# A change to a kernel

A Trainium2 kernel in raw Bass. Each change is traced through the code before it is run; then its result is given, and at the end why.

## The inputs

The reference program's inputs, by name, type and shape:

~~~text
x: float32 [32, 128, 128]
ctx_1024: float32 [32, 77, 128]
L0_xattn_Wq1: float32 [128, 128]
L0_xattn_Wkv1: float32 [128, 256]
L0_xattn_Wo1: float32 [128, 128]
L0_xattn_bo1: float32 [128]
L0_xattn_Wq2: float32 [128, 128]
L0_xattn_Wkv2: float32 [128, 256]
L0_xattn_Wo2: float32 [128, 128]
L0_xattn_bo2: float32 [128]
L0_xattn_Wff1: float32 [128, 1024]
L0_xattn_bff1: float32 [1024]
L0_xattn_Wff2: float32 [512, 128]
L0_xattn_bff2: float32 [128]
L0_xattn_ln1_s: float32 [128]
L0_xattn_ln1_b: float32 [128]
L0_xattn_ln2_s: float32 [128]
L0_xattn_ln2_b: float32 [128]
L0_xattn_ln3_s: float32 [128]
L0_xattn_ln3_b: float32 [128]
L1_xattn_sa_ln_g: float32 [128]
L1_xattn_sa_ln_b: float32 [128]
L1_xattn_sa_in_w: float32 [384, 128]
L1_xattn_sa_in_b: float32 [384]
L1_xattn_sa_out_w: float32 [128, 128]
L1_xattn_sa_out_b: float32 [128]
L1_xattn_ca_q_ln_g: float32 [128]
L1_xattn_ca_q_ln_b: float32 [128]
L1_xattn_ca_kv_ln_g: float32 [128]
L1_xattn_ca_kv_ln_b: float32 [128]
L1_xattn_ca_in_w: float32 [384, 128]
L1_xattn_ca_in_b: float32 [384]
L1_xattn_ca_out_w: float32 [128, 128]
L1_xattn_ca_out_b: float32 [128]
L1_xattn_moe_ln_g: float32 [128]
L1_xattn_moe_ln_b: float32 [128]
L1_xattn_router_w: float32 [8, 128]
L1_xattn_router_b: float32 [8]
L1_xattn_e_fc1_w: float32 [8, 512, 128]
L1_xattn_e_fc1_b: float32 [8, 512]
L1_xattn_e_fc2_w: float32 [8, 128, 512]
L1_xattn_e_fc2_b: float32 [8, 128]
L2_xattn_qkv_w: float32 [384, 128]
L2_xattn_sa_out_w: float32 [128, 128]
L2_xattn_sa_out_b: float32 [128]
L2_xattn_r_w1: float32 [128, 128]
L2_xattn_r_b1: float32 [128]
L2_xattn_r_w2: float32 [1, 128]
L2_xattn_r_b2: float32 [1]
L2_xattn_ca_in_w: float32 [384, 128]
L2_xattn_ca_in_b: float32 [384]
L2_xattn_ca_out_w: float32 [128, 128]
L2_xattn_ca_out_b: float32 [128]
L2_xattn_ff_w1: float32 [512, 128]
L2_xattn_ff_b1: float32 [512]
L2_xattn_ff_w2: float32 [128, 512]
L2_xattn_ff_b2: float32 [128]
L2_xattn_n1_g: float32 [128]
L2_xattn_n1_b: float32 [128]
L2_xattn_n2_g: float32 [128]
L2_xattn_n2_b: float32 [128]
L2_xattn_n3_g: float32 [128]
L2_xattn_n3_b: float32 [128]
L3_xattn_ln1_g: float32 [128]
L3_xattn_ln1_b: float32 [128]
L3_xattn_ln2_g: float32 [128]
L3_xattn_ln2_b: float32 [128]
L3_xattn_ln3_g: float32 [128]
L3_xattn_ln3_b: float32 [128]
L3_xattn_Wq_s: float32 [128, 128]
L3_xattn_Wk_s: float32 [128, 128]
L3_xattn_Wv_s: float32 [128, 128]
L3_xattn_proj_s_w: float32 [128, 128]
L3_xattn_proj_s_b: float32 [128]
L3_xattn_Wq_c: float32 [128, 128]
L3_xattn_Wk_c: float32 [128, 128]
L3_xattn_Wv_c: float32 [128, 128]
L3_xattn_proj_c_w: float32 [128, 128]
L3_xattn_proj_c_b: float32 [128]
L3_xattn_w1: float32 [128, 512]
L3_xattn_b1: float32 [512]
L3_xattn_w2: float32 [512, 128]
L3_xattn_b2: float32 [128]
~~~

## The kernel

This version passes the check below. Parts that the changes do not touch are left out, as marked.

~~~python
import concourse.bass as bass
from concourse import mybir
from contextlib import ExitStack
ALU = mybir.AluOpType
ACT = mybir.ActivationFunctionType
AX = mybir.AxisListType
F32 = mybir.dt.float32
BF16 = mybir.dt.bfloat16
U32 = mybir.dt.uint32
B, S, C, D = 32, 128, 77, 128
H, DH = 16, 8
HH = H // 2
GB = 4
NG = B // GB
T = GB * S
CT = GB * C
F = 512
NC = F // 128
# ... lines 19 to 22 left out
Q_PARTS = (0, 0, 0, 1, 1, 2)
K_PARTS = (0, 1, 2, 0, 1, 0)
ROWS = DH * len(Q_PARTS)
MROWS = 3
PHASES = []
# ... lines 28 to 31 left out
SCALE_SELF = (64 ** -0.5, DH ** -0.5, D ** -0.5, D ** -0.5)
SCALE_CROSS = (64 ** -0.5, DH ** -0.5, DH ** -0.5, D ** -0.5)
# ... lines 34 to 53 left out
grows(ATT, q_psum=1, k_psum=1, v_psum=1, q_copied=2, k_copied=2, q_resid=1, k_resid=1, q_mid=1, k_mid=1,
      q_low=1, k_low=1, q_stacked0=96, k_stacked0=96, q_stacked1=96, k_stacked1=96, v_ready=GB, sums_done=GB,
      s_psum=4 * GB, max_read=4 * GB, m_split=3 * GB, m_parts=GB, mT_psum=GB, mT_ready=GB,
      m_stacked0=32 * GB // 2, m_stacked1=32 * GB // 2, st_psum=4 * GB, exp_done=4 * GB,
      pv_done=GB, rec_ready=GB, att_ready=GB, o_psum=GB, x_added=GB)
# ... lines 59 to 70 left out
def count(name, phase, group=0, more=0):
# ... lines 72 to 74 left out
class Step:
    def __init__(self, phase, i, n0):
        self.phase, self.i, self.n0, self.b = phase, i, n0, n0 % GB
        self.chained = PHASES[phase][0] == "self"
    def batch(self, off=0):
        if self.i is not None:
            return self.phase, self.i * (2 * GB) + (self.n0 + off)
        n = self.n0 + off
        return (self.phase, n) if n < B or not self.chained else (self.phase + 1, n - B)
    def group(self, off=0):
        if self.i is not None:
            return self.phase, self.i * 2 + (self.n0 // GB + off)
        g = self.n0 // GB + off
        return (self.phase, g) if g < NG or not self.chained else (self.phase + 1, g - NG)
    def pairs(self, off=0):
        phase, n = self.batch(off)
        return phase, n // 2 if self.i is None else self.i * GB + (self.n0 + off) // 2
    def ctx_pair(self):
        return self.group(2)[1] // 2 if self.i is None else self.i + (self.n0 // GB + 2) // 2
    def has(self, off):
        return self.i is not None or (0 <= self.n0 + off and (self.n0 + off < B or self.chained))
    def has_group(self, off):
        return self.i is not None or (0 <= self.n0 // GB + off and (self.n0 // GB + off < NG or self.chained))
    def feeds(self, n):
        return self.i is None and not self.chained and self.n0 == n
    def routes_blocks(self):
        return self.i is None and self.n0 == 2 - 2 * GB and PHASES[self.phase] == ("self", 2)
# ... lines 102 to 121 left out
def wait(eng, sem, value):
    if not isinstance(value, int):
        assert value.min_val >= 0, (sem, value.min_val)
    if not (isinstance(value, int) and value <= 0):
        eng.wait_ge(sem, value)
# ... lines 127 to 129 left out
def xattn_kernel(nc, x, ctx_in, weights, cols, rows, tiles, out):
    with ExitStack() as stack:
# ... lines 132 to 135 left out
        X = sb("X", [S, B, D])
# ... lines 137 to 142 left out
        EPS4 = sb("EPS4", [128, GB])
        NHALF = sb("NHALF", [128, GB])
# ... lines 145 to 150 left out
        XT = sb("XT", [128, 2, T])
        CST = sb("CST", [C, GB, 6])
        CMV = sb("CMV", [C, GB, 2])
        CVE = sb("CVE", [C, GB])
        CRSTD = sb("CRSTD", [C, GB])
        CX = sb("CX", [C, 2, GB, D])
        CXT = sb("CXT", [128, 2, CT])
# ... lines 158 to 161 left out
        QS = sb("QS", [128, 2, HH, T], BF16)
# ... lines 163 to 165 left out
        XB = sb("XB", [S, 2, GB, D])
# ... lines 167 to 169 left out
        MT = sb("MT", [2 * MROWS * HH, 2, S], BF16)
# ... lines 171 to 190 left out
        O_BANK, M_BANK = psum("OB"), psum("MB")
        A_BANK = [psum("A0"), psum("A1")]
        sem = {name: stack.enter_context(nc.semaphore(name))
               for name in [*GROWS, *CTX_NORM, *ONCE, "x_loaded", "rest_loaded", "w_loaded0", "w_loaded1", "w_loaded2", "w_loaded3",
                            "params_loaded", "consts_set", "stacks_set", "pt_cleared", "consts_copied", "stored", "passed"]}
        def at(name, phase, group=0, more=0):
            return sem[name], count(name, phase, group, more)
        def col(name, k=0):
            c = COLS[name][0] + k
            return COL[:, c:c + 1]
# ... lines 201 to 204 left out
        def att_w(phase, k):
            kind, layer = PHASES[phase]
            at0 = LAYER_AT[layer] + (ATT_COLS if kind == "cross" else 0) + k * D
            return W[:, at0:at0 + D]
# ... lines 209 to 211 left out
        def x_done(phase, group):
            if phase < 0:
                return sem["x_loaded" if isinstance(group, int) and group <= 2 else "rest_loaded"], 16
# ... lines 215 to 217 left out
        def is_cross(phase):
            return PHASES[phase][0] == "cross"
        def nk(phase):
            return S if PHASES[phase][0] == "self" else C
# ... lines 222 to 225 left out
        def normed_ctx(phase):
            return PHASES[phase] == ("cross", 1)
        block = stack.enter_context(nc.Block())
        @block.sync
        def _(sp):
            sp.dma_start(X[:, 0:2 * GB, :], x[0:2 * GB].rearrange("b s d -> s b d")).then_inc(sem["x_loaded"], 16)
# ... lines 232 to 234 left out
            for layer in range(4):
                a, z = LAYER_AT[layer], LAYER_AT[layer + 1]
                sp.dma_start(W[:, a:z], weights[:, a:z]).then_inc(sem[f"w_loaded{layer}"], 16)
                if layer == 0:
                    sp.dma_start(X[:, 2 * GB:, :], x[2 * GB:].rearrange("b s d -> s b d")).then_inc(sem["rest_loaded"], 16)
            sp.wait_ge(sem["stacks_set"], 5)
            def stack_parts(done, src, dst, parts, width, hh, par):
                for r, part in enumerate(parts):
                    sp.dma_start(dst[64 * hh + DH * r:64 * hh + DH * (r + 1), par, :, 0:width],
                                 src[64 * hh:64 * hh + 64, part, 0:width]).then_inc(done, 16)
            def attention(st):
                par = st.n0 // GB % 2
                if st.b == 1 and st.has_group(2) and is_cross(st.group(2)[0]):
                    phase, g = st.group(2)
                    wait(sp, *at("cT_psum", phase, g - 1))
                    sp.dma_start(CX[:, par, :, :], ctx_in[bass.ds(g * GB, GB)].rearrange("b s d -> s b d"))\
                      .then_inc(sem[f"c_loaded{par}"], 16)
                if st.b == 3 and st.has_group(2):
# ... lines 253 to 256 left out
                    stack_parts(sem["q_stacked0"], QP, QS, Q_PARTS, T, 0, par)
                    wait(sp, *at("k_low", phase2, g2 + 1))
                    stack_parts(sem["k_stacked0"], KP, KS, K_PARTS, GB * nk(phase2), 0, par)
                if st.b == 0 and st.has_group(1):
                    phase, g = st.group(1)
                    wait_alone(sp, *at("st_psum", phase, g - 1), sem["passed"])
                    stack_parts(sem["q_stacked1"], QP, QS, Q_PARTS, T, 1, 1 - par)
                if st.b == 1 and st.has_group(1):
                    phase, g = st.group(1)
                    stack_parts(sem["k_stacked1"], KP, KS, K_PARTS, GB * nk(phase), 1, 1 - par)
            def store(phase):
                def emit(g, par, first, last):
                    wait(sp, *x_done(phase, g + 1))
                    sp.dma_start(out[bass.ds(g * GB, GB)].rearrange("b s d -> s b d") if not isinstance(g, int)
                                 else out[g * GB:(g + 1) * GB].rearrange("b s d -> s b d"),
                                 X[:, bass.ds(g * GB, GB), :] if not isinstance(g, int)
                                 else X[:, g * GB:(g + 1) * GB, :]).then_inc(sem["stored"], 16)
                feed_steps(sp, emit)
                sp.wait_ge(sem["stored"], 16 * NG)
# ... lines 276 to 282 left out
        def _(pool):
            nc.gpsimd.memset(EPS4[:, :], EPS).then_inc(sem["consts_set"], 1)
            nc.gpsimd.memset(NHALF[:, :], -0.5).then_inc(sem["consts_set"], 1)
# ... lines 286 to 292 left out
            def rstd(phase, g):
                wait(pool, *at("x_moments", phase, g + 1))
                wait(pool, *at("x_normed", phase, g))
                nc.gpsimd.tensor_tensor(VE[:, :], MV[:, :, 1], EPS4[:, :], ALU.add).then_inc(sem["x_eps"], 1)
                wait(pool, *at("x_eps", phase, g + 1))
                nc.gpsimd.tensor_tensor(RSTD[:, :], VE[:, :], NHALF[:, :], ALU.pow).then_inc(sem["x_rstd"], 1)
            def add_out_bias(phase, g, par, bias):
# ... lines 300 to 302 left out
                nc.gpsimd.tensor_tensor(
                    XB[:, par, :, :], X[:, bass.ds(g * GB, GB), :] if not isinstance(g, int) else X[:, g * GB:(g + 1) * GB, :],
                    bias.unsqueeze(1).to_broadcast([S, GB, D]), ALU.add).then_inc(sem["xb_ready"], 1)
            def attention(st):
                par = st.n0 // GB % 2
                if st.has(1):
                    phase, n = st.batch(1)
                    p1 = (st.n0 + 1) % 2
                    wait(pool, *at("max_read", phase, 0, 4 * (n + 1)))
                    wait_alone(pool, *at("mT_psum", phase, 0, n - 1), sem["passed"])
                    negm = NEGM[:, p1, :].rearrange("p (a h) -> p a h", a=2)
                    mr = MR[:, :].rearrange("p (a h) -> p a h", a=2)
                    nc.gpsimd.tensor_copy(MP[:, p1, :, 0, :], negm).then_inc(sem["m_split"], 1)
                    wait(pool, *at("m_split", phase, 0, 3 * n + 1))
                    nc.gpsimd.tensor_tensor(mr, negm, MP[:, p1, :, 0, :], ALU.subtract).then_inc(sem["m_split"], 1)
                    wait_alone(pool, *at("m_split", phase, 0, 3 * n + 2), sem["passed"])
                    nc.gpsimd.tensor_copy(MP[:, p1, :, 1, :], mr).then_inc(sem["m_split"], 1)
                    wait(pool, *at("m_split", phase, 0, 3 * n + 3))
                    nc.gpsimd.tensor_tensor(MP[:, p1, :, 2, :], mr, MP[:, p1, :, 1, :], ALU.subtract)\
                      .then_inc(sem["m_parts"], 1)
                if st.b == 1 and st.has_group(2):
                    phase, g = st.group(2)
                    rstd(phase, g)
                    if normed_ctx(phase):
                        pool.wait_ge(sem["c_moments"], GB * (g + 1))
                        wait(pool, sem["c_normed"], GB * g)
                        nc.gpsimd.tensor_tensor(CVE[:, :], CMV[:, :, 1], EPS4[0:C, :], ALU.add).then_inc(sem["c_eps"], 1)
                        pool.wait_ge(sem["c_eps"], g + 1)
                        nc.gpsimd.tensor_tensor(CRSTD[:, :], CVE[:, :], NHALF[0:C, :], ALU.pow).then_inc(sem["c_rstd"], 1)
                if st.feeds(B - 3):
                    rstd(st.phase + 1, 0)
                if st.feeds(B) and PHASES[st.phase + 1][0] == "moe":
                    gates(st.phase + 1, 0)
                if st.b == 2 and st.has_group(2):
                    phase, g = st.group(2)
                    for f, p, w, c in ((QF, QP, T, "q"), (KF, KP, GB * nk(phase), "k")):
                        wait(pool, *at(f"{c}_copied", phase, g + 1))
                        nc.gpsimd.tensor_tensor(f[:, 0:w], f[:, 0:w], p[:, 0, 0:w], ALU.subtract)\
                          .then_inc(sem[f"{c}_resid"], 1)
                if st.b == 3 and st.has_group(2):
                    phase, g = st.group(2)
                    for f, p, w, c in ((QF, QP, T, "q"), (KF, KP, GB * nk(phase), "k")):
                        wait(pool, *at(f"{c}_mid", phase, g + 1))
                        nc.gpsimd.tensor_tensor(p[:, 2, 0:w], f[:, 0:w], p[:, 1, 0:w], ALU.subtract)\
                          .then_inc(sem[f"{c}_low"], 1)
                if st.phase and not st.n0 and st.i is None:
                    wait(pool, *x_done(st.phase - 1, NG))
                if st.b == 1 and st.has_group(0):
                    phase, g = st.group(0)
                    add_out_bias(phase, g, par, row(f"bo{PHASES[phase][1]}{letter(phase)}"))
            def gates(phase, g):
                wait(pool, *at("top_diff", phase, g + 1))
                wait(pool, *at("gate_steps", phase, g))
                nc.gpsimd.tensor_tensor(GATE[:, 1, :], EULER[:, :], GATE[:, 0, :], ALU.pow).then_inc(sem["top_exp"], 1)
            def feed(phase):
                kind, layer = PHASES[phase]
                wait(pool, *x_done(phase - 1, NG))
                def emit(g, par, first, last):
                    if not last:
                        rstd(phase, g + 1)
                    if kind != "moe":
# ... lines 364 to 375 left out
        def _(dve):
            nc.vector.memset(V32[:, :, :, :, :], 0.0).then_inc(sem["stacks_set"], 1)
            for par in range(2):
                nc.vector.memset(KS[:, par, :, :], 1.0).then_inc(sem["stacks_set"], 1)
                nc.vector.memset(QS[:, par, :, :], 0.0).then_inc(sem["stacks_set"], 1)
# ... lines 381 to 386 left out
            def xs(g, b=None):
                if b is None:
                    return X[:, g * GB:(g + 1) * GB, :] if isinstance(g, int) else X[:, bass.ds(g * GB, GB), :]
# ... lines 390 to 399 left out
            def normalise(phase, g):
                wait(dve, *at("x_rstd", phase, g + 1))
                wait(dve, *at("xT_psum", phase, g))
                for b in range(GB):
                    nc.vector.tensor_scalar(XN[:, b:b + 1, :], xs(g, b), MV[:, b, 0:1], RSTD[:, b:b + 1],
                                            ALU.subtract, ALU.mult).then_inc(sem["x_normed"], 1)
            def ctx_moments(phase, g, pair, par):
                dve.wait_ge(*at(f"c_loaded{par}", phase, 0, 16 * (pair + 1)))
                wait(dve, sem["c_rstd"], g)
                for b in range(GB):
                    nc.vector.bn_stats(CST[:, b, :], CX[:, par, b, :]).then_inc(sem["c_stats"], 1)
                for b in range(GB):
                    wait_alone(dve, sem["c_stats"], GB * g + b + 1, sem["passed"])
                    nc.vector.bn_aggr(CMV[:, b, :], CST[:, b, :]).then_inc(sem["c_moments"], 1)
# ... lines 414 to 416 left out
            def block_router(phase):
                n = [0]
                def done(ins):
                    n[0] += 1
                    ins.then_inc(sem["mask_steps"], 1)
                    dve.wait_ge(sem["mask_steps"], n[0])
                dve.wait_ge(*at("k_psum", phase, 1))
                done(nc.vector.tensor_reduce(KM[:, :], A_BANK[0][:, 0:S].rearrange("p (a t) -> p a t", a=2), AX.X, ALU.add))
                done(nc.vector.tensor_scalar(KMEAN[:, :], KM[:, :], 1.0 / 64, None, ALU.mult))
                dve.wait_ge(sem["mask_psum"], 2)
                done(nc.vector.tensor_scalar(RL[:, 0, :], A_BANK[0][:, 0:2], col("r2"), None, ALU.add))
                dve.wait_ge(sem["mask_exp"], 1)
                done(nc.vector.tensor_scalar(RL[:, 2, :], RL[:, 1, :], 1.0, None, ALU.add))
                done(nc.vector.reciprocal(RL[:, 3, :], RL[:, 2, :]))
                done(nc.vector.tensor_scalar(RL[:, 4, :], RL[:, 3, :], 0.5, None, ALU.is_gt))
                done(nc.vector.tensor_copy(KQ[0:64, :], RL[0:64, 4, 0:1]))
                done(nc.vector.tensor_copy(KQ[64:128, :], RL[64:128, 4, 1:2]))
                done(nc.vector.tensor_scalar(RL[:, 5, :], RL[:, 4, :], KQ[:, 0:1], None, ALU.mult))
                done(nc.vector.tensor_scalar(RL[:, 2, :], RL[:, 5, :], 1.0, -HIDE, ALU.subtract, ALU.mult))
                for m, name in ((2, "causal"), (3, "causalT")):
                    for j in range(2):
                        done(nc.vector.tensor_scalar(MASK[:, m, 64 * j:64 * j + 64], tile(name)[:, 64 * j:64 * j + 64],
                                                     RL[:, 2, j:j + 1], None, ALU.add))
            def route(phase, g, par):
                wait(dve, *at("lg_psum", phase, g + 1))
                rb = COL[:, COLS["router"][0]:COLS["router"][0] + E].unsqueeze(1).to_broadcast([S, GB, E])
                nc.vector.tensor_tensor(LG[:, :, :], A_BANK[1][:, 0:GB * E].rearrange("p (b e) -> p b e", b=GB), rb, ALU.add)\
                  .then_inc(sem["lg_ready"], 1)
                wait_alone(dve, *at("lg_ready", phase, g + 1), sem["passed"])
                for b in range(GB):
                    nc.vector.max(TOPV[:, b, :], LG[:, b, :]).then_inc(sem["top_vals"], 1)
                for b in range(GB):
                    wait_alone(dve, *at("top_vals", phase, g, b + 1), sem["passed"])
                    nc.vector.max_index(TOPI[:, b, :], TOPV[:, b, :], LG[:, b, :]).then_inc(sem["top_idx"], 1)
                wait(dve, *at("top_exp", phase, g))
                nc.vector.tensor_tensor(GATE[:, 0, :], TOPV[:, :, 1], TOPV[:, :, 0], ALU.subtract).then_inc(sem["top_diff"], 1)
                wait(dve, *at("top_idx", phase, g + 1))
                nc.vector.tensor_copy(IDX[:, :, :], TOPI[:, :, 0:2]).then_inc(sem["gate_steps"], 1)
                wait(dve, *at("top_exp", phase, g + 1))
                nc.vector.tensor_scalar(GATE[:, 2, :], GATE[:, 1, :], 1.0, None, ALU.add).then_inc(sem["gate_steps"], 1)
                wait(dve, *at("gate_steps", phase, g, 2))
                nc.vector.reciprocal(GATE[:, 3, :], GATE[:, 2, :]).then_inc(sem["gate_steps"], 1)
                wait(dve, *at("gate_steps", phase, g, 3))
                nc.vector.tensor_tensor(GATE[:, 4, :], GATE[:, 1, :], GATE[:, 3, :], ALU.mult).then_inc(sem["gate_steps"], 1)
                wait(dve, *at("gate_steps", phase, g, 4))
                iota = COL[:, COLS["iota"][0]:COLS["iota"][0] + E]
                for b in range(GB):
                    nc.vector.tensor_scalar(ONE1[:, b, :], iota, IDX[:, b, 0:1], GATE[:, 3, b:b + 1],
                                            ALU.is_equal, ALU.mult).then_inc(sem["coef_one"], 1)
                    nc.vector.tensor_scalar(ONE2[:, b, :], iota, IDX[:, b, 1:2], GATE[:, 4, b:b + 1],
                                            ALU.is_equal, ALU.mult).then_inc(sem["coef_one"], 1)
                wait(dve, *at("coef_one", phase, g + 1))
                nc.vector.tensor_tensor(COEF[:, par, :, :], ONE1[:, :, :], ONE2[:, :, :], ALU.add)\
                  .then_inc(sem["coef_ready"], 1)
            def route_sum(phase, g, par):
                wait(dve, *at("coefT_psum", phase, g + 1))
                nc.vector.tensor_copy(COEFT[:, :], A_BANK[1][0:E, :]).then_inc(sem["coefT_ready"], 1)
                wait(dve, *at("b2_psum", phase, g + 1))
                nc.vector.tensor_tensor(XB[:, par, :, :], A_BANK[1][:, :].rearrange("p (b d) -> p b d", b=GB), xs(g), ALU.add)\
                  .then_inc(sem["acc_ready"], 1)
            def attention(st):
                par = st.n0 // GB % 2
                def row_max(u):
                    phase, n = st.batch(2)
                    keys, p2 = nk(phase), st.n0 % 2
                    if u == 0:
                        wait(dve, *at("m_parts", phase, 0, n - 1))
                    wait(dve, *at("s_psum", phase, 0, 4 * n + u + 1))
                    nc.vector.tensor_reduce(NEGM[:, p2, 4 * u:4 * u + 4],
                                            S_BANK[u % 2][:, 0:4 * keys].rearrange("p (h k) -> p h k", h=4),
                                            AX.X, ALU.max, negate=True).then_inc(sem["max_read"], 1)
                if st.has(2):
# ... lines 489 to 494 stand in the diff
                    phase, g = st.group(2)
                    keys = nk(phase)
                    for f, p, w, c in ((QF, QP, T, "q"), (KF, KP, GB * keys, "k")):
                        wait(dve, *at(f"{c}_resid", phase, g + 1))
                        nc.vector.tensor_copy(p[:, 1, 0:w], f[:, 0:w]).then_inc(sem[f"{c}_mid"], 1)
                if st.b == 2 and st.has_group(2) and normed_ctx(st.group(2)[0]):
                    _, g = st.group(2)
                    dve.wait_ge(sem["c_rstd"], g + 1)
# ... lines 503 to 516 stand in the diff
                    nc.vector.reciprocal(REC[:, :], O_BANK[:, 0:S]).then_inc(sem["rec_ready"], 1)
                if st.feeds(B - 3):
                    moments(st.phase + 1, 0)
                if st.feeds(B - 2):
                    normalise(st.phase + 1, 0)
                if st.has(-1):
                    phase, n = st.batch(-1)
                    wait(dve, *at("pv_done", phase, 0, n + 1))
                    wait(dve, *at("rec_ready", phase, 0, n + 1))
# ... lines 526 to 538 stand in the diff
                    wait(dve, *at("v_psum", phase, g + 1))
                    wait(dve, *at("pv_done", phase, g - 1))
                    vb = A_BANK[0 if is_cross(phase) else 1][0:keys, :].rearrange("p (c r e) -> p c r e", r=4, e=DH)
                    v32 = v_columns(keys, 1 - par)
                    if biased(phase):
                        bias = row(f"bv{PHASES[phase][1]}{letter(phase)}")[0:keys, :]\
                            .rearrange("p (c r e) -> p c r e", r=4, e=DH)
                        for b in range(GB):
                            nc.vector.tensor_tensor(v32[:, 4 * b:4 * b + 4], vb[:, 4 * b:4 * b + 4], bias, ALU.add)\
                              .then_inc(sem["v_ready"], 1)
                    else:
# ... lines 550 to 567 stand in the diff
            def feed(phase):
                kind, layer = PHASES[phase]
                def mix(g, e, par):
                    wait(dve, *at("y_psum", phase, g, e + 1))
                    wait(dve, *at("acc_ready", phase, g + 1))
                    bank = (O_BANK, M_BANK)[e % 2]
                    for b in range(GB):
                        if e:
                            wait(dve, *at("y_read", phase, g, GB * (e - 1) + b + 1))
                        nc.vector.scalar_tensor_tensor(
                            xs(g, b) if e == E - 1 else XB[:, par, b:b + 1, :],
                            bank[:, b * D:(b + 1) * D].unsqueeze(1), COEF[:, par, b, e:e + 1], XB[:, par, b:b + 1, :],
                            ALU.mult, ALU.add).then_inc(sem["y_read"], 1)
                def emit_moe(g, par, first, last):
                    for e in range(E):
                        if e == 1 and not last:
                            moments(phase, g + 1)
                        if e == 2 and not last:
                            normalise(phase, g + 1)
                        if e == 4 and not last:
                            route(phase, g + 1, 1 - par)
# ... lines 589 to 598 left out
                def finish(g, par):
                    wait(dve, *at("y_psum", phase, g + 1))
                    wait(dve, *at("xb_ready", phase, g + 1))
                    nc.vector.tensor_tensor(xs(g), (O_BANK, M_BANK)[par][:, :].rearrange("p (b d) -> p b d", b=GB),
                                            XB[:, par, :, :], ALU.add).then_inc(sem["y_read"], 1)
                def emit(g, par, first, last):
                    if last:
                        lead_in(attention, phase, 0)
                    if kind == "geglu":
# ... lines 608 to 610 left out
                        for c in range(NC):
                            wait(dve, *at("fc1_psum", phase, g, c + 1))
                            wait(dve, *at("gate_done", phase, g, c + 1))
                            nc.vector.scalar_tensor_tensor(
                                PT[:, par, 4 * c:4 * c + 4, :].rearrange("p h s -> p (h s)"), S_BANK[c % 2][:, :], col("h0", c),
                                GL[:, c % 2, :], ALU.add, ALU.mult).then_inc(sem["hid_done"], 1)
                            if c == 0 and not last:
                                moments(phase, g + 1)
                            if c == 2 and not last:
                                normalise(phase, g + 1)
                    elif not last:
                        moments(phase, g + 1)
                        normalise(phase, g + 1)
# ... lines 624 to 631 left out
                feed_steps(dve, emit_moe if kind == "moe" else emit)
# ... lines 633 to 638 left out
        def _(act):
            act.wait_ge(sem["params_loaded"], 48)
            def turned(phase, g, par):
                k = f"{PHASES[phase][1]}{letter(phase)}"
                wait(act, *at("xT_psum", phase, g + 1))
                if PHASES[phase][0] in ATT:
                    wait(act, *at("v_psum", phase, g - 1))
                else:
                    wait(act, *at("y_psum", phase, g - 1))
                nc.scalar.activation(XT[:, par, :], A_BANK[0][:, :], ACT.Identity, bias=col("b" + k), scale=col("g" + k))\
# ... lines 649 to 654 stand in the diff
                    scale = (SCALE_CROSS if is_cross(phase) else SCALE_SELF)[PHASES[phase][1]]
                    if u == 0:
                        wait(act, *at("pv_done", phase, 0, n - 1))
                        if is_cross(phase):
                            act.wait_ge(sem["pt_cleared"], 2 * PHASES[phase][1] + 1 + (st.n0 % B > 0))
                    wait(act, *at("st_psum", phase, 0, 4 * n + u + 1))
                    nc.scalar.activation(PT[0:keys, st.n0 % 2, 4 * u:4 * u + 4, :].rearrange("p h s -> p (h s)"),
                                         T_BANK[u % 2][0:keys, :], ACT.Exp, scale=scale).then_inc(sem["exp_done"], 1)
                if st.has(0):
                    exps(0)
# ... lines 665 to 680 stand in the diff
                        if c == "k" and st.routes_blocks():
                            act.wait_ge(sem["mask_steps"], 1)
                        bias = col(f"b{c}{PHASES[phase][1]}{letter(phase)}") if biased(phase) else 0.0
                        nc.scalar.activation(f[:, 0:w], bank[:, 0:w], ACT.Identity, bias=bias).then_inc(sem[f"{c}_copied"], 1)
                        nc.scalar.activation(p[:, 0, 0:w], bank[:, 0:w], ACT.Identity, bias=bias).then_inc(sem[f"{c}_copied"], 1)
                    if st.routes_blocks():
                        act.wait_ge(sem["mask_psum"], 1)
# ... lines 688 to 708 stand in the diff
                kind, layer = PHASES[phase]
                func = {"geglu": ACT.Gelu_apprx_sigmoid, "moe": ACT.Gelu}.get(kind, ACT.Relu if layer == 2 else ACT.Gelu)
                wait(act, *at("pv_done", phase))
                def hidden(g, e, par):
                    unit = e if kind == "moe" else 0
                    up = e % 2 if kind == "moe" else par
                    wait(act, *at("y_psum", phase, g, unit - 1))
                    for c in range(NC):
                        wait(act, *at("fc1_psum", phase, g, NC * unit + c + 1))
                        nc.scalar.activation(PT[:, up, 4 * c:4 * c + 4, :].rearrange("p h s -> p (h s)"),
                                             (T_BANK[0], S_BANK[0], T_BANK[1], S_BANK[1])[c][:, :], func,
                                             bias=col(f"h{layer}", NC * e + c)).then_inc(sem["hid_done"], 1)
                def emit(g, par, first, last):
                    if kind == "geglu":
                        for c in range(NC):
                            wait(act, *at("gate_psum", phase, g, c + 1))
                            wait(act, *at("hid_done", phase, g, c - 1))
                            nc.scalar.activation(GL[:, c % 2, :], T_BANK[c % 2][:, :], func, bias=col("h0", NC + c))\
# ... lines 727 to 729 left out
                    else:
                        for e in range(E):
                            hidden(g, e, par)
                            if e == 2 and not last:
                                turned(phase, g + 1, 1 - par)
                            if last and 1 <= e <= len(LEAD_IN):
                                lead_in(attention, phase, e - 1)
                    if kind != "moe" and not last:
                        turned(phase, g + 1, 1 - par)
                    if kind != "moe" and last:
# ... lines 740 to 747 left out
        def _(pe):
# ... lines 749 to 754 left out
            def turn(phase, g):
                wait(pe, *at("x_normed", phase, g + 1))
                for b in range(GB):
                    last = nc.tensor.transpose(A_BANK[0][:, b * S:(b + 1) * S], XN[:, b, :], ident)
                last.then_inc(sem["xT_psum"], 1)
            ff_router = COL[:, COLS["router_w"][0]:COLS["router_w"][0] + E]
            def route(phase, g, par):
                wait(pe, *at("xT_ready", phase, g + 1))
                wait(pe, *at("acc_ready", phase, g))
                for b in range(GB):
                    last = nc.tensor.matmul(A_BANK[1][:, b * E:(b + 1) * E], XT[:, par, b * S:(b + 1) * S],
                                            ff_router, start=True, stop=True, skip_group_check=True)
                last.then_inc(sem["lg_psum"], 1)
# ... lines 768 to 778 left out
            def attention(st):
# ... lines 780 to 785 left out
                def scores(u):
                    phase, n = st.batch(2)
                    keys = nk(phase)
                    hh, h0 = u // 2, 4 * (u % 2)
                    g2, b2 = (st.n0 + 2) // GB % 2, (st.n0 + 2) % GB
                    if u % 2 == 0 and b2 == 0:
                        _, g = st.group(1)
                        wait(pe, *at(f"q_stacked{hh}", phase, g + 1))
                        wait(pe, *at(f"k_stacked{hh}", phase, g + 1))
# ... lines 795 to 798 left out
                    for j in range(4):
                        last = nc.tensor.matmul(bank[:, j * keys:(j + 1) * keys],
                                                QS[64 * hh:64 * hh + ROWS, g2, h0 + j, b2 * S:(b2 + 1) * S],
                                                KS[64 * hh:64 * hh + ROWS, g2, h0 + j, b2 * keys:(b2 + 1) * keys],
                                                start=not masked(phase), stop=True, skip_group_check=True)
                    last.then_inc(sem["s_psum"], 1)
                def scores_t(u):
                    phase, n = st.batch(0)
                    keys = nk(phase)
                    hh, h0 = u // 2, 4 * (u % 2)
                    if u == 0:
                        wait(pe, *at(f"m_stacked{st.n0 % 2}", phase, 0, 32 * (st.pairs(0)[1] + 1)))
# ... lines 811 to 814 left out
                    for j in range(4):
                        last = nc.tensor.matmul(bank[0:keys, j * S:(j + 1) * S],
                                                KS[64 * hh:64 * hh + 64, par, h0 + j, st.b * keys:(st.b + 1) * keys],
                                                QS[64 * hh:64 * hh + 64, par, h0 + j, st.b * S:(st.b + 1) * S],
                                                start=not masked(phase), stop=True, skip_group_check=True)
                    last.then_inc(sem["st_psum"], 1)
                if st.i is None and PHASES[st.phase] == ("self", 2) and st.n0 == -2:
                    pe.wait_ge(sem["mask_steps"], 14)
                for u in range(2):
                    if st.has(0):
                        scores_t(u)
                    if st.has(2):
# ... lines 827 to 848 stand in the diff
                    if st.n0 == -1 and st.phase:
                        wait_alone(pe, *x_done(st.phase - 1, NG), sem["passed"])
                    nc.tensor.transpose(M_BANK[0:2 * MROWS * HH, 0:S // 2].bitcast(BF16),
                                        MP[:, (st.n0 + 1) % 2, :, :, :].rearrange("p a m h -> p (a m h)"), IDENT_B[:, :])\
                      .then_inc(sem["mT_psum"], 1)
                def probs_times(products):
                    gp, bp = (st.n0 - 1) // GB % 2, (st.n0 - 1) % GB
                    for r in range(4):
                        if r == 2 and not products and st.has(1):
                            turn_maxima()
                        for j in range(4):
                            h = 4 * j + r
                            left = V32[:, gp, bp, h, :] if products else ONES32[:, r, :]
                            bank = M_BANK[:, S:2 * S] if products else O_BANK[:, 0:S]
                            last = nc.tensor.matmul(bank[4 * DH * j:4 * DH * (j + 1), :], left,
                                                    PT[:, (st.n0 - 1) % 2, h, :],
                                                    start=r == 0, stop=r == 3, skip_group_check=True)
                    last.then_inc(sem["pv_done" if products else "sums_done"], 1)
                if st.has(-1):
                    phase, n = st.batch(-1)
                    wait(pe, *at("exp_done", phase, 0, 4 * (n + 1)))
                    wait(pe, *at("x_added", phase, 0, n))
                    probs_times(False)
                elif st.has(1):
                    turn_maxima()
                if st.b == 2 and st.has_group(2):
                    phase, g = st.group(2)
                    if is_cross(phase):
                        if normed_ctx(phase):
                            pe.wait_ge(sem["c_normed"], GB * (g + 1))
                        else:
                            pe.wait_ge(*at(f"c_loaded{par}", phase, 0, (st.ctx_pair() + 1) * 16))
# ... lines 881 to 886 stand in the diff
                    wait(pe, *(at("mT_ready", st.batch(1)[0], 0, st.batch(1)[1] + 1) if st.has(1) else at("mT_ready", st.phase, NG)))
                    probs_times(True)
                if st.b == 2 and st.has_group(2):
                    phase, g = st.group(2)
                    cross = is_cross(phase)
                    if cross:
                        wait(pe, *at("cT_ready", phase, g + 1))
                    src = CXT[:, par, :] if cross else XT[:, par, :]
                    nc.tensor.matmul(A_BANK[1 if cross else 0][:, 0:GB * nk(phase)], att_w(phase, 1), src,
                                     start=True, stop=True).then_inc(sem["k_psum"], 1)
                    if st.routes_blocks():
                        wait(pe, *at("k_copied", phase, g + 1))
                        pe.wait_ge(sem["mask_steps"], 2)
                        nc.tensor.matmul(A_BANK[0][:, 0:2], tile("rw1"), KMEAN[:, :], start=True, stop=True)\
                          .then_inc(sem["mask_psum"], 1)
                        pe.wait_ge(sem["mask_relu"], 1)
# ... lines 903 to 926 stand in the diff
            def feed(phase):
                kind, layer = PHASES[phase]
                def fc1(g, e, par):
                    unit = e if kind == "moe" else 0
                    wait(pe, *at("xT_ready", phase, g + 1))
                    for c in range(NC):
                        if kind == "geglu":
                            wait(pe, *at("gate_done", phase, g, c - 1))
                            nc.tensor.matmul(T_BANK[c % 2][:, :], ff_w(phase, F + c * 128, 128), XT[:, par, :],
                                             start=True, stop=True).then_inc(sem["gate_psum"], 1)
                            wait(pe, *at("hid_done", phase, g, c - 1))
                            nc.tensor.matmul(S_BANK[c % 2][:, :], ff_w(phase, c * 128, 128), XT[:, par, :],
                                             start=True, stop=True).then_inc(sem["fc1_psum"], 1)
                        else:
                            wait(pe, *at("hid_done", phase, g, NC * unit + c - NC + 1))
                            nc.tensor.matmul((T_BANK[0], S_BANK[0], T_BANK[1], S_BANK[1])[c][:, :],
                                             ff_w(phase, e * 2 * F + c * 128, 128), XT[:, par, :],
                                             start=True, stop=True).then_inc(sem["fc1_psum"], 1)
                def fc2(g, e, par):
                    unit = e if kind == "moe" else 0
                    up = e % 2 if kind == "moe" else par
                    first_col = (2 * F if kind == "geglu" else e * 2 * F + F)
                    wait(pe, *at("hid_done", phase, g, NC * (unit + 1)))
                    if kind == "moe":
# ... lines 951 to 953 left out
                    for b in range(GB):
                        for c in range(NC):
                            last = nc.tensor.matmul((O_BANK, M_BANK)[up][:, b * D:(b + 1) * D],
                                                    PT[:, up, 4 * c + b, :],
                                                    ff_w(phase, first_col + c * D, D), start=c == 0, stop=c == NC - 1,
                                                    skip_group_check=True)
# ... lines 960 to 964 left out
                def emit(g, par, first, last):
                    for e in range(E if kind == "moe" else 1):
                        fc1(g, e, par)
                        if not last and (kind != "moe" or e == 2):
                            wait(pe, *at("xT_ready", phase, g + 1))
# ... lines 970 to 977 left out
                        if first and not e:
                            wait(pe, *x_done(phase - 1, NG))
# ... lines 980 to 1037 left out
    for tag, bias in (("1s", L[1]("sa_in_b")), ("1q", L[1]("ca_in_b")), ("2q", L[2]("ca_in_b"))):
# ... lines 1039 to 1054 left out
    at = np.arange(128)
# ... lines 1056 to 1072 left out
~~~

## The check

Each version is built for the chip and then run in the instruction-level simulator with its race detector on. The run must end, and the outputs must be finite and agree with the reference within bounds. A version can fail by a data race, a semaphore race, a deadlock, NaN or inf, wrong values, a read of memory that it has not written, or a refusal by the build. The simulator fills memory that was never written with NaN and refuses most reads of bytes that still belong to an earlier tile. The race detector takes semaphore waits and drains, with what follows from them, as order. Queue order serves between TensorE's matmuls and transposes, except in the row-tile case below; on another engine it does not order a compute instruction's write after an earlier compute instruction's read, whatever the distance. It also counts as data races, when nothing orders them, two engines on one PSUM bank and 32-partition quadrant, reads included; two matmuls from different row tiles of one tiling mode into one bank and quadrant; and two Pool instructions in which different Q7 cores both read or both write the same 16 partitions, the cores being counted from each operand's start partition. A wait on an engine's compute instruction covers its earlier compute instructions. Most reads of SBUF or PSUM bytes last written under another tensor's name are refused, padding included.

## Change 1, to the kernel above

~~~diff
--- before.py
+++ after.py
@@ -489,6 +489,14 @@
                     row_max(0)
                 if st.has(2):
                     row_max(1)
+                if st.has(1):
+                    phase, n = st.batch(1)
+                    p1 = (st.n0 + 1) % 2
+                    wait(dve, *at("mT_psum", phase, 0, n + 1))
+                    phase, pairs = st.pairs(1)
+                    wait(dve, *at(f"m_stacked{p1}", phase, 0, 32 * pairs))
+                    nc.vector.tensor_copy(MT[:, p1, :], M_BANK[0:2 * MROWS * HH, 0:S // 2].bitcast(BF16))\
+                      .then_inc(sem["mT_ready"], 1)
                 if st.b == 1 and st.has_group(2):
                     moments(*st.group(2))
                 if st.b == 3 and st.has_group(2):
@@ -503,14 +511,6 @@
                     for b in range(GB):
                         nc.vector.tensor_scalar(CX[:, par, b, :], CX[:, par, b, :], CMV[:, b, 0:1], CRSTD[:, b:b + 1],
                                                 ALU.subtract, ALU.mult).then_inc(sem["c_normed"], 1)
-                if st.has(1):
-                    phase, n = st.batch(1)
-                    p1 = (st.n0 + 1) % 2
-                    wait(dve, *at("mT_psum", phase, 0, n + 1))
-                    phase, pairs = st.pairs(1)
-                    wait(dve, *at(f"m_stacked{p1}", phase, 0, 32 * pairs))
-                    nc.vector.tensor_copy(MT[:, p1, :], M_BANK[0:2 * MROWS * HH, 0:S // 2].bitcast(BF16))\
-                      .then_inc(sem["mT_ready"], 1)
                 if st.has(-1):
                     phase, n = st.batch(-1)
                     wait(dve, *at("sums_done", phase, 0, n + 1))
@@ -526,13 +526,23 @@
                     nc.vector.tensor_tensor(AT[:, :], M_BANK[:, S:2 * S], REC[:, :], ALU.mult).then_inc(sem["att_ready"], 1)
                 if st.i is None and st.chained and st.n0 >= B - 1:
                     nc.vector.memset(PT[64:128, (st.n0 + 1) % 2, :, :], 0.0).then_inc(sem["pt_cleared"], 1)
+                if st.has(2):
+                    row_max(2)
+                    row_max(3)
+                if st.has(-1):
+                    phase, n = st.batch(-1)
+                    gp, bp = (st.n0 - 1) // GB % 2, (st.n0 - 1) % GB
+                    wait(dve, *at("o_psum", phase, 0, n + 1))
+                    phase, g = st.group(0 if st.b else -1)
+                    wait(dve, *at("xb_ready", phase, g + 1))
+                    dst = X[:, n:n + 1, :] if isinstance(n, int) else X[:, bass.ds(n, 1), :]
+                    nc.vector.tensor_tensor(dst, O_BANK[:, 0:D].unsqueeze(1), XB[:, gp, bp:bp + 1, :], ALU.add)\
+                      .then_inc(sem["x_added"], 1)
                 if st.b == 1 and st.has_group(2):
                     phase, g = st.group(2)
-                    normalise(phase, g)
                     if normed_ctx(phase):
                         ctx_moments(phase, g, st.ctx_pair(), par)
-                if st.routes_blocks():
-                    block_router(st.phase)
+                    normalise(phase, g)
                 if st.b == 0 and st.has_group(1):
                     phase, g = st.group(1)
                     keys = nk(phase)
@@ -550,18 +560,6 @@
                         for b in range(0, GB, 2):
                             nc.vector.tensor_copy(v32[:, 4 * b:4 * b + 8], vb[:, 4 * b:4 * b + 8])\
                               .then_inc(sem["v_ready"], 2)
-                if st.has(2):
-                    row_max(2)
-                    row_max(3)
-                if st.has(-1):
-                    phase, n = st.batch(-1)
-                    gp, bp = (st.n0 - 1) // GB % 2, (st.n0 - 1) % GB
-                    wait(dve, *at("o_psum", phase, 0, n + 1))
-                    phase, g = st.group(0 if st.b else -1)
-                    wait(dve, *at("xb_ready", phase, g + 1))
-                    dst = X[:, n:n + 1, :] if isinstance(n, int) else X[:, bass.ds(n, 1), :]
-                    nc.vector.tensor_tensor(dst, O_BANK[:, 0:D].unsqueeze(1), XB[:, gp, bp:bp + 1, :], ALU.add)\
-                      .then_inc(sem["x_added"], 1)
                 if st.feeds(B) and PHASES[st.phase + 1][0] == "moe":
                     route(st.phase + 1, 0, 0)
                     route_sum(st.phase + 1, 0, 0)
@@ -649,6 +647,15 @@
                   .then_inc(sem["xT_ready"], 1)
             def attention(st):
                 par = st.n0 // GB % 2
+                def stack_maxima():
+                    phase, n = st.batch(1)
+                    p1 = (st.n0 + 1) % 2
+                    g1, b1 = (st.n0 + 1) // GB, (st.n0 + 1) % GB
+                    wait(act, *at("mT_ready", phase, 0, n + 1))
+                    for hh in range(2):
+                        act.dma_start(QS[64 * hh + ROWS:64 * hh + ROWS + MROWS, g1 % 2, :, b1 * S:(b1 + 1) * S],
+                                     MT[hh * MROWS * HH:(hh + 1) * MROWS * HH, p1, :])\
+                          .then_inc(sem[f"m_stacked{p1}"], 16)
                 def exps(u):
                     phase, n = st.batch(0)
                     keys = nk(phase)
@@ -665,16 +672,21 @@
                     exps(1)
                 if st.b == 2 and st.has_group(2):
                     phase, g = st.group(2)
+                    turned(phase, g, par)
+                if st.has(1):
+                    stack_maxima()
+                if st.b == 2 and st.has_group(2):
+                    phase, g = st.group(2)
                     cross = is_cross(phase)
+                    if cross:
+                        wait(act, *at("cT_psum", phase, g + 1))
+                        if normed_ctx(phase):
+                            nc.scalar.activation(CXT[:, par, :], A_BANK[1][:, 0:CT], ACT.Identity,
+                                                 bias=col("b1c"), scale=col("g1c")).then_inc(sem["cT_ready"], 1)
+                        else:
+                            nc.scalar.activation(CXT[:, par, :], A_BANK[1][:, 0:CT], ACT.Copy).then_inc(sem["cT_ready"], 1)
                     for f, p, w, c, bank in ((QF, QP, T, "q", A_BANK[0 if cross else 1]),
                                              (KF, KP, GB * nk(phase), "k", A_BANK[1 if cross else 0])):
-                        if c == "k" and cross:
-                            wait(act, *at("cT_psum", phase, g + 1))
-                            if normed_ctx(phase):
-                                nc.scalar.activation(CXT[:, par, :], A_BANK[1][:, 0:CT], ACT.Identity,
-                                                     bias=col("b1c"), scale=col("g1c")).then_inc(sem["cT_ready"], 1)
-                            else:
-                                nc.scalar.activation(CXT[:, par, :], A_BANK[1][:, 0:CT], ACT.Copy).then_inc(sem["cT_ready"], 1)
                         wait(act, *at(f"{c}_psum", phase, g + 1))
                         wait(act, *at(f"{c}_low", phase, g))
                         wait(act, *at(f"{c}_stacked1", phase, g))
@@ -688,21 +700,9 @@
                         nc.scalar.activation(RH[:, :], A_BANK[0][:, 0:2], ACT.Relu, bias=col("r1")).then_inc(sem["mask_relu"], 1)
                         act.wait_ge(sem["mask_steps"], 3)
                         nc.scalar.activation(RL[:, 1, :], RL[:, 0, :], ACT.Exp, scale=-1.0).then_inc(sem["mask_exp"], 1)
-                if st.has(1):
-                    phase, n = st.batch(1)
-                    p1 = (st.n0 + 1) % 2
-                    g1, b1 = (st.n0 + 1) // GB, (st.n0 + 1) % GB
-                    wait(act, *at("mT_ready", phase, 0, n + 1))
-                    for hh in range(2):
-                        act.dma_start(QS[64 * hh + ROWS:64 * hh + ROWS + MROWS, g1 % 2, :, b1 * S:(b1 + 1) * S],
-                                     MT[hh * MROWS * HH:(hh + 1) * MROWS * HH, p1, :])\
-                          .then_inc(sem[f"m_stacked{p1}"], 16)
                 if st.has(0):
                     exps(2)
                     exps(3)
-                if st.b == 1 and st.has_group(2):
-                    phase, g = st.group(2)
-                    turned(phase, g, par)
                 if st.feeds(B - 2):
                     turned(st.phase + 1, 0, 0)
             def feed(phase):
@@ -827,22 +827,9 @@
                         scores(u)
                 if st.b == 2 and st.has_group(2):
                     phase, g = st.group(2)
-                    cross = is_cross(phase)
-                    wait(pe, *at("xT_ready", phase, g + 1))
-                    nc.tensor.matmul(A_BANK[0 if cross else 1][:, :], att_w(phase, 0), XT[:, par, :],
-                                     start=True, stop=True).then_inc(sem["q_psum"], 1)
-                if st.b == 0 and st.has_group(1):
-                    phase, g = st.group(1)
-                    cross, keys = is_cross(phase), nk(phase)
-                    wait(pe, *at("q_copied", phase, g + 1))
-                    src = CXT if cross else XT
-                    for b in range(GB):
-                        last = nc.tensor.matmul(A_BANK[0 if cross else 1][0:keys, b * D:(b + 1) * D],
-                                                src[:, 1 - par, b * keys:(b + 1) * keys], att_w(phase, 2),
-                                                start=True, stop=True, skip_group_check=True)
-                    last.then_inc(sem["v_psum"], 1)
-                if st.feeds(B) and PHASES[st.phase + 1][0] == "moe":
-                    route(st.phase + 1, 0, 0)
+                    wait(pe, *at("v_ready", phase, g))
+                    wait(pe, *at("k_copied", phase, g))
+                    turn(phase, g)
                 def turn_maxima():
                     phase, n = st.batch(1)
                     wait_alone(pe, *at("m_parts", phase, 0, n + 1), sem["passed"])
@@ -881,6 +868,14 @@
                         for b in range(GB):
                             last = nc.tensor.transpose(A_BANK[1][:, b * C:(b + 1) * C], CX[:, par, b, :], ident[0:C, 0:C])
                         last.then_inc(sem["cT_psum"], 1)
+                if st.b == 2 and st.has_group(2):
+                    phase, g = st.group(2)
+                    cross = is_cross(phase)
+                    wait(pe, *at("xT_ready", phase, g + 1))
+                    nc.tensor.matmul(A_BANK[0 if cross else 1][:, :], att_w(phase, 0), XT[:, par, :],
+                                     start=True, stop=True).then_inc(sem["q_psum"], 1)
+                if st.feeds(B) and PHASES[st.phase + 1][0] == "moe":
+                    route(st.phase + 1, 0, 0)
                 if st.has(-1):
                     phase, g = st.group(0 if st.b else -1)
                     wait(pe, *at("v_ready", phase, g + 1))
@@ -903,24 +898,29 @@
                         nc.tensor.matmul(A_BANK[0][:, 0:2], tile("rw2"), RH[:, :], start=True, stop=True)\
                           .then_inc(sem["mask_psum"], 1)
                         pe.wait_ge(sem["mask_steps"], 3)
+                if st.b == 0 and st.has_group(1):
+                    phase, g = st.group(1)
+                    cross, keys = is_cross(phase), nk(phase)
+                    wait(pe, *at("q_copied", phase, g + 1))
+                    src = CXT if cross else XT
+                    for b in range(GB):
+                        last = nc.tensor.matmul(A_BANK[0 if cross else 1][0:keys, b * D:(b + 1) * D],
+                                                src[:, 1 - par, b * keys:(b + 1) * keys], att_w(phase, 2),
+                                                start=True, stop=True, skip_group_check=True)
+                    last.then_inc(sem["v_psum"], 1)
                 for u in (2, 3):
                     if st.has(0):
                         scores_t(u)
                     if st.has(2):
                         scores(u)
-                if st.feeds(B - 2):
-                    wait(pe, *at("v_ready", st.phase, NG))
-                    turn(st.phase + 1, 0)
                 if st.has(-1):
                     phase, n = st.batch(-1)
                     wait(pe, *at("att_ready", phase, 0, n + 1))
                     nc.tensor.matmul(O_BANK[:, 0:D], AT[:, :], att_w(phase, 3), start=True, stop=True)\
                       .then_inc(sem["o_psum"], 1)
-                if st.b == 1 and st.has_group(2):
-                    phase, g = st.group(2)
-                    wait(pe, *at("v_ready", phase, g))
-                    wait(pe, *at("k_copied", phase, g))
-                    turn(phase, g)
+                if st.feeds(B - 2):
+                    wait(pe, *at("v_ready", st.phase, NG))
+                    turn(st.phase + 1, 0)
                 if st.feeds(B) and PHASES[st.phase + 1][0] == "moe":
                     route_turn(st.phase + 1, 0, 0)
                     route_bias(st.phase + 1, 0)
~~~

### Trace

1. The diff, in order.
- DVE hunks 1 and 2: the `mT_ready` copy (`M_BANK` columns 0:64 into `MT`) moves from before the reciprocal to just after `row_max(1)`.
- DVE hunk 3: `row_max(2)`, `row_max(3)` and the `x_added` add (`O_BANK`, `XB`, `X`) move up, right after `att_ready`. `normalise` and `ctx_moments` swap. The two lines `if st.routes_blocks():` and `block_router(st.phase)` go.
- DVE hunk 4: the old place of `row_max(2)`, `row_max(3)` and `x_added` is emptied.
- ACT hunks: the maxima DMAs become `stack_maxima()`, issued before the q/k copies. `turned` moves from the end of b==1 to the start of b==2. The `CXT` activation comes before q's copy.
- PE hunks: `turn` moves from the end of b==1 to b==2 before the sums. The q matmul goes after the cT transposes, V goes after k, `route` goes after q, and the `feeds(B - 2)` turn goes after the output matmul.

2. Does the early mT copy starve? At a middle self step, n0=6, DVE waits `mT_psum` for batch 7. PE reaches `turn_maxima()` inside `probs_times(False)`, at r == 2. It needs `m_parts` of batch 7, whose `max_read` comes from DVE's row maxima of step 5. The sums also need `exp_done` of batch 5 and `x_added` of batches up to 4, both from step 5. None of these needs DVE to go past the copy in step 6, so it is reached.

3. Is `M_BANK` safe between PE and DVE? PE's products wait for `mT_ready`. DVE's `AT` read comes after `pv_done`, and PE's output matmul waits `att_ready` before the next step's transpose. Those waits order the bank's accesses in both directions.

4. Does the moved `turn` overwrite `A_BANK[0]` while someone reads it? At n0=6 the group is 3. PE waits `v_ready` for the three groups before it and `k_copied` for them. In a self phase A0 last held k, covered by `k_copied`. In a cross phase A0 last held V, read by DVE and covered by `v_ready`. `XN` was written at b==1, n0=5, and `turn` waits `x_normed`. Nothing is left open there.

5. Do ACT and PE cross each other at b==2? ACT does exps 0 and 1, then `turned` (needs `xT_psum`), then `stack_maxima` (needs `mT_ready`), then `CXT` and q. PE does the scores, `turn`, the sums with the mT transpose, cT, then q (needs `xT_ready`). DVE supplies `mT_ready` early in its step. V for the previous group was issued at n0=4, so `turned`'s `v_psum` wait is met. The order is consistent.

6. `O_BANK` next. `x_added` waits `o_psum`, and the next sums wait `x_added`. PE issues the output matmul after scores 2 and 3. DVE has `row_max(2)` and `row_max(3)` in front of the add, so S banks drain normally. At b==0, V needs `q_copied` from the earlier b==2 step. DVE's V read follows `x_added`, while PE has V before the output matmul and needs `v_ready` for that group only at a later step. That progresses.

7. The add also waits `xb_ready`. Who produces it at b==1? With st.b == 1, `st.group(0 if st.b else -1)` is the current group, so DVE waits `xb_ready` g+1. Pool issues this group's `add_out_bias` in the same step, under `if st.b == 1 and st.has_group(0)`, near the end of its body.

8. What precedes it on Pool? At b==1 with `has_group(2)`, `rstd` comes first. It needs `x_moments`, which DVE issues before the add, and the previous `x_normed`, so it clears. For `normed_ctx(phase)` Pool then does `pool.wait_ge(sem["c_moments"], GB * (g + 1))`. `c_moments` is incremented only by `ctx_moments`, and DVE now calls that after the `x_added` add.

9. Numbers for phase ("cross", 1), n0=1: group(2) gives g=2, so Pool waits `c_moments` >= 12, with 8 from groups 0 and 1. DVE at n0=1 has `has(-1)` true and waits `xb_ready` for group 0's increment, which Pool has not issued. DVE cannot reach the four `bn_aggr` instructions that would bring 12. Pool cannot reach `add_out_bias`. That is a cycle on every schedule. In the old order, `ctx_moments` came before the add, and Pool's later `c_rstd` and `xb_ready` followed.

10. Can it strike still earlier? The self phase feeding cross 1 is chained. At n0=25, group(2) is 8 - NG = 0 of ("cross", 1), so Pool waits `c_moments` >= 4. DVE waits at its add of batch 24 for `xb_ready` of group 6, which Pool issues after that wait. The same cycle closes there. The `PHASES` list is left out, but `normed_ctx` and the `b1c`/`g1c` columns serve this phase.

11. Is `block_router` called anywhere else? The diff adds no call, and no printed line calls it. Every printed increment of `mask_steps` comes from its `done`. The left-out DVE lines are unchanged from a version in which this call existed, and a second call would restart the count from zero.

12. Consumers of `mask_steps`: `routes_blocks` holds at n0 = 2 - 8 = -6 of ("self", 2), where b is 2 and group(2) is 0. ACT executes `act.wait_ge(sem["mask_steps"], 1)` before k's copy, PE executes `pe.wait_ge(sem["mask_steps"], 2)` after `k_copied`, and at n0=-2 PE waits for 14. With no increment the value stays 0. ACT stops, then PE, then the rest. This is a second, independent hang, with no dependence on timing.

13. Remaining places. The `CXT` activation before q's copy needs `cT_psum`, and PE issues the cT transposes before the q matmul, so it clears. The `feeds(B - 2)` turn after the output matmul waits `v_ready` for all NG groups, the last V having been issued at n0=24. `route` writes A1 after q's place and waits `xT_ready`. No operand changes its form, memory or engine, so the build rules have nothing new to refuse.

14. Weighing: the bank moves in steps 3, 4 and 6 are covered by waits, and no race was found in the printed lines. Two hangs are certain. The Pool/DVE cycle over `c_moments` and `xb_ready` around ("cross", 1) is met first. The `mask_steps` wait with no producer follows in ("self", 2). The forecast is a deadlock.

Verdict before the run: it deadlocks (chance of passing: 2 in 100).

### Result

The version deadlocked.

~~~text
DeadlockException: Deadlock detected!
simulate(): machine quiescent with 21 timeline(s) still parked — deadlock:
  core 0 I-14429: parked on SemWait { wait: SyncWait { sync_type: semaphore, id: 105, ant_name: Some("xT_psum"), wait_mode: sem_ge_imm, wait_value: Some(33), wait_reg: None }, receive_overhead_ns: 4 }
  core 0 I-21792: parked on SemWait { wait: SyncWait { sync_type: semaphore, id: 104, ant_name: Some("x_normed"), wait_mode: sem_ge_imm, wait_value: Some(132), wait_reg: None }, receive_overhead_ns: 29 }
  core 0 I-2848: parked on SemWait { wait: SyncWait { sync_type: semaphore, id: 164, ant_name: Some("c_moments"), wait_mode: sem_ge_imm, wait_value: Some(4), wait_reg: None }, receive_overhead_ns: 35 }
  core 0 I-588: parked on SemWait { wait: SyncWait { sync_type: semaphore, id: 132, ant_name: Some("st_psum"), wait_mode: sem_ge_imm, wait_value: Some(366), wait_reg: None }, receive_overhead_ns: 0 }
[cut]
~~~

## Trying a fix

Step 10 found the cycle: Pool's parked `c_moments` wait for 4; PE's `x_normed` 132 and ACT's `xT_psum` 33 follow it. DVE's wait is cut. Step 11's missing `block_router` is the second fault. The moments return before the add, the call after `normalise`; `normalise` stays late.

~~~diff
--- before.py
+++ after.py
@@ -530,4 +530,8 @@
                     row_max(2)
                     row_max(3)
+                if st.b == 1 and st.has_group(2):
+                    phase, g = st.group(2)
+                    if normed_ctx(phase):
+                        ctx_moments(phase, g, st.ctx_pair(), par)
                 if st.has(-1):
                     phase, n = st.batch(-1)
@@ -541,7 +545,7 @@
                 if st.b == 1 and st.has_group(2):
                     phase, g = st.group(2)
-                    if normed_ctx(phase):
-                        ctx_moments(phase, g, st.ctx_pair(), par)
                     normalise(phase, g)
+                if st.routes_blocks():
+                    block_router(st.phase)
                 if st.b == 0 and st.has_group(1):
                     phase, g = st.group(1)
~~~

`ctx_moments` waits only for `c_loaded`, an earlier `c_rstd` and its own statistics, so Pool gets its count and can raise `xb_ready`. Reuse of `CMV` stays behind the `pv_done` wait. `block_router` supplies all 14 `mask_steps`, and at n0=-6 no row maximum or add stands beside it. The open risk is a race among the other moved lines, or in left-out lines, that the deadlock hid. Chance of passing: 77 in 100.

The patched version passed the check.

The run confirms that the patched version completes the check without either hang; it was not run on a chip. The patch cures the cycle, giving up one part of the change: `ctx_moments` stands before the `x_added` add again, though now behind `row_max(2)` and `row_max(3)`. `normalise` stays late. Both edits ran together, so neither is proven alone; that the missing `block_router` hangs rests on the code.

## Why change 1 failed

The rule comes from the code: on one engine, a wait must not stand before an increment that the wait's own producer needs first. Before the change, `ctx_moments` stood ahead of the add on DVE, so Pool had its count before DVE asked for Pool's result. A chip would hang too; the Trainium skill's page "Debugging Trainium Hangs" lists unsatisfiable semaphore waits as a cause.

The trace in hindsight. The forecast was right, by the real cause. Steps 7 and 8 found the pair, and step 10 placed it where the run stopped. Step 9's case, `n0` = 1 with 12, is a later instance that this run never reaches; step 10 names the earlier one. Step 10 leans on the left-out `PHASES` for the self phase before ("cross", 1); the printed numbers support it. Steps 11 and 12, on the missing `block_router`, are sound from the printed lines, taking it as given that the left-out `PHASES` holds ("self", 2) and that no left-out line calls `block_router`, but the hang they predict was not run, since the first deadlock stops the kernel. The patched version restores the call. The moves cleared in steps 2 to 6 and 13 stand in the patched version.

To carry over. When a change puts a block behind a wait on the same engine, list what that wait's producer must itself wait for before it signals, and check that none of it is raised by that block. When a diff removes a call without re-adding it, look for the waits on its semaphore that remain.
